# A change to a kernel

A Trainium2 kernel in raw Bass. Each change is traced through the code before it is run; then its result is given, and at the end why.

## The kernel

This version passes the check below. Parts that the changes do not touch are left out, as marked.

~~~python
from contextlib import ExitStack
import concourse.bass as bass
from concourse import mybir
from concourse.alu_op_type import AluOpType as ALU
F32 = mybir.dt.float32
F32R = mybir.dt.float32r
I32 = mybir.dt.int32
ACT = mybir.ActivationFunctionType
AX = mybir.AxisListType
P = 128
BANK = 512
SKIPS = 4
GATES = 4
I, F, G, O = range(GATES)
LN_EPS = 1e-5
LOG_EPS = 1e-8
SLOPE = 0.2
FLT_MAX = 3.4028234e38
BT = 4
GNN_SLOTS = 4
def loop(engine, first, end):
    return engine.bass.Fori(first, end, engines=(engine.engine,), hint_back_edge=True)
class LstmPhase:
    def __init__(self, p, batches, pairs, n_batch, items_before, f_before):
        self.p, self.batches, self.pairs = p, batches, pairs
# ... lines 26 to 45 left out
    for p, batches, pairs in ((1, 4, 4), (2, 8, 2), (3, 8, 2), (4, 16, 2)):
# ... lines 47 to 49 left out
def front(nc, hT_hi, hT_lo, ident, adj_sb, psum, x, adj, Wg0, bg0, Wg1, bg1, Wih, Whh, bih, bhh):
# ... lines 51 to 55 left out
    with ExitStack() as ctx:
        def sb(name, shape, dt=F32):
            return ctx.enter_context(nc.sbuf_tensor(name, shape, dt))
        def sem(name):
            return ctx.enter_context(nc.semaphore(name))
# ... lines 61 to 63 left out
        ones = sb("ones", [P, 1])
# ... lines 65 to 72 left out
        bias = sb("bias", [P, SKIPS * GATES])
# ... lines 74 to 103 left out
        CREDIT = 2
        hi_bt = hT_hi[:, :].rearrange("p (b t) -> p b t", t=P)
        lo_bt = hT_lo[:, :].rearrange("p (b t) -> p b t", t=P)
        def windows_at(ph, view, it, tile, t):
            first = (it * (2 * ph.pairs) + tile) * ph.batches
# ... lines 109 to 141 left out
        def _(pe):
# ... lines 143 to 151 left out
            for p in range(SKIPS):
                pe.wait_ge(w_loaded[p % 2], 32 * (p // 2 + 1))
                for j in range(2):
                    if p >= 1:
                        pe.wait_ge(w_lo_ready, 2 * (p - 1) + j + 1)
                    for g in range(GATES):
                        mm = pe.transpose(psum[:, 4 + j, g * P:(g + 1) * P], w_raw[:, p % 2, j, g, :], ident[:, :])
# ... lines 159 to 163 left out
            with loop(pe, 0, gnn_iters) as it:
                for s in range(GNN_SLOTS):
                    pe.wait_ge(x_loaded[s], it * 16 + 16)
                    for b in range(BT):
                        mm = pe.matmul(psum[:, 2 * s, b * P:(b + 1) * P], x_tile[s][:, b, :], adjT[:, :], start=True, stop=True)
                    mm.then_inc(ax_psum, 1)
                for s in range(GNN_SLOTS):
# ... lines 171 to 174 left out
                    for b in range(BT):
                        mm = pe.matmul(out[:, b * P:(b + 1) * P], axT[s][:, b * P:(b + 1) * P], wg0[:, :], start=False,
                                       stop=(b == BT - 1), skip_group_check=True)
                    mm.then_inc(h1_psum, 1)
                for s in range(GNN_SLOTS):
                    pe.wait_ge(h1_ready, it * GNN_SLOTS + s + 1)
                    for b in range(BT):
                        mm = pe.matmul(psum[:, 2 * s, b * P:(b + 1) * P], h1[s][:, b, :], adjT[:, :], start=True, stop=True)
# ... lines 183 to 189 left out
            for ph in phases:
                with loop(pe, 0, ph.iters) as it:
                    for tile, t, k, forgets in ph.body():
# ... lines 193 to 200 left out
                        for g in order:
# ... lines 202 to 205 left out
                            mm = pe.matmul(out, wl, xh, start=False, stop=(t == 0))
# ... lines 207 to 219 left out
        def _(act):
# ... lines 221 to 225 left out
            with loop(act, 0, gnn_iters) as it:
# ... lines 227 to 229 left out
                for s in range(GNN_SLOTS):
                    act.wait_ge(ah_psum, it * GNN_SLOTS + s + 1)
                    act.activation(ahT[s], psum[:, 2 * s, :], ACT.Copy).then_inc(ahT_ready, 1)
                for s in range(GNN_SLOTS):
                    act.wait_ge(h2_psum, it * GNN_SLOTS + s + 1)
                    cols = bass.ds(it * (GNN_SLOTS * TW) + s * TW, TW)
                    act.activation(hT_hi[:, cols], psum[:, 2 * s + 1, :], ACT.Relu).then_inc(h2_hi, 1)
            act.wait_ge(b_ready, 1)
            act.wait_ge(h1_ready, tiles)
            for ph in phases:
                with loop(act, 0, ph.iters) as it:
# ... lines 241 to 245 left out
                    for tile, t, k, forgets in ph.body():
# ... lines 247 to 249 left out
                        for g in ((I, G, O) if t == 0 else (F, I, G, O)):
                            act.wait_ge(gate_psum[g], nf if g == F else n + 1)
                            if g == O:
                                act.wait_ge(h_mul, n + (CREDIT - 1))
# ... lines 254 to 270 left out
        def _(dve):
            dve.memset(ones[:, :], 1.0).then_inc(ones_ready, 1)
            dve.memset(start[:, 0:1], 0.0).then_inc(h2_done, GNN_SLOTS)
            dve.memset(start[:, 1:2], 0.0).then_inc(gates_read, CREDIT)
            dve.memset(start[:, 2:3], 0.0).then_inc(h_done, CREDIT)
            dve.memset(start[:, 3:4], 0.0).then_inc(h_mul, CREDIT)
# ... lines 277 to 279 left out
            dve.tensor_tensor(b_sum[:, :], b_raw[:, 0, :], b_raw[:, 1, :], ALU.add).then_inc(b_summed, 1)
# ... lines 281 to 285 left out
            dve.tensor_copy(bias[:, :], psum[:, 2, 0:SKIPS * GATES]).then_inc(b_ready, 1)
# ... lines 287 to 302 left out
            for ph in phases:
                with loop(dve, 0, ph.iters) as it:
                    def place(tile, t, k):
# ... lines 306 to 309 left out
                    def split(tile, t, k):
                        n = it * ph.per_iter + (ph.items_before + k)
                        hi, lo, full = place(tile, t, k)
                        dve.wait_ge(h_mul, n + (CREDIT + 1))
# ... lines 314 to 317 left out
                    for tile, t, k, forgets in ph.body():
# ... lines 319 to 322 left out
                        if t > 0:
                            dve.wait_ge(f_ready, nf)
                            dve.tensor_tensor(c, c, gate[s][F][:, 0:ph.width], ALU.mult).then_inc(fc_done, 1)
# ... lines 326 to 330 left out
                        else:
# ... lines 332 to 334 left out
                            dve.tensor_tensor(c, c, i_g, ALU.add).then_inc(c_ready, 1)
# ... lines 336 to 339 left out
                        dve.tensor_tensor(h_full[s][:, 0:ph.width], gate[s][O][:, 0:ph.width], tanh_c[s][:, 0:ph.width],
                                          ALU.mult).then_inc(h_mul, 1)
# ... lines 342 to 347 left out
def back(nc, hT_hi, hT_lo, ident, adj_sb, psum, x, W_lin, W_val, a, W_out, src, dst, out):
# ... lines 349 to 351 left out
    HEADS, DH = a.shape
    E = src.shape[0]
    EC = E // P
    GROUP = P // HEADS
    groups = B // GROUP
    pairs = GROUP // BT // 2
    GT = 2 * pairs
    KEPT = 2 * pairs + 1
    kept_from = [(1 + g * pairs) % KEPT for g in range(groups)]
# ... lines 361 to 365 left out
    with ExitStack() as ctx:
        def sb(name, shape, dt=F32):
            return ctx.enter_context(nc.sbuf_tensor(name, shape, dt))
        def sem(name):
            return ctx.enter_context(nc.semaphore(name))
        x1_kept = sb("x1_kept", [P, KEPT * 2 * BT, P])
        room = sb("room", [P, 2 * EC * TW + 2 * TW])
        space, taken = [x1_kept[:, :, :].rearrange("p b d -> p (b d)")], [0]
        def part(width):
            taken[0] += width
            return space[0][:, taken[0] - width:taken[0]]
        edge_row_i = part(2 * E).bitcast(I32).rearrange("p (j e) -> p j e", j=2)
        edge_col_i = sb("edge_col_i", [P, 2, EC], I32)
        edge_row = part(2 * E).rearrange("p (j e) -> p j e", j=2)
        edge_col = sb("edge_col", [P, EC, 2])
        count_i = part(E).bitcast(I32)
        count = part(E)
        index_i = sb("index_i", [P, EC], I32)
        index = sb("index", [P, EC])
        key_row = part(E)
        key_col = sb("key_col", [P, EC])
        less = part(E)
        rank = sb("rank", [P, EC])
        permute = part(EC * E).rearrange("p (c e) -> p c e", c=EC)
        spread = part(2 * EC * P).rearrange("p (j c n) -> p j c n", j=2, c=EC)
        sorted_row = part(2 * E).rearrange("p (j e) -> p j e", j=2)
# ... lines 392 to 421 stand in the diff
        moments = sb("moments", [P, 2, BT, 2])
        var_eps = sb("var_eps", [P, 2, BT])
        rstd = sb("rstd", [P, 2, BT])
        minus_mean = sb("minus_mean", [P, 2, BT])
        shift = sb("shift", [P, 2, BT])
        taken[0] = 0
# ... lines 428 to 458 stand in the diff
            with loop(engine, 0, pairs - 1) as j:
                yield j, False
            yield pairs - 1, last
        @block.sync
        def _(sp):
            for s in range(2):
                sp.dma_start(x_res[:, s], x[s * BT:(s + 1) * BT].rearrange("b t d -> t b d")).then_inc(x_loaded[s], 16)
            with loop(sp, 0, tiles // 2 - 1) as it:
                for s in range(2):
                    sp.wait_ge(S["y_done"], 2 * it + s + 1)
                    sp.dma_start(x_res[:, s], x[bass.ds((2 * it + 2 + s) * BT, BT)].rearrange("b t d -> t b d")).then_inc(x_loaded[s], 16)
        @block.gpsimd
        def _(pool):
            for j, e in enumerate((src, dst)):
                pool.dma_start(edge_row_i[:, j, :], e.rearrange("(a e) -> a e", a=1).broadcast_to([P, E])).then_inc(S["rows_loaded"], 16)
# ... lines 474 to 496 stand in the diff
                    cols = bass.ds((k + s) * TW, TW)
# ... lines 498 to 504 stand in the diff
                with loop(pool, 0, pairs - (phase == "edges" and g == groups - 1)) as j:
                    if phase == "edges":
# ... lines 507 to 521 stand in the diff
                for c in range(EC):
                    pe.matmul(psum[:, 2, j * E:(j + 1) * E], spread[:, j, c, :], permute[:, c, :], start=(c == 0), stop=(c == EC - 1))
            for r in range(EC):
                for c in range(EC):
                    mm = pe.matmul(psum[:, 3, 2 * r:2 * r + 2], permute[:, c, r * P:(r + 1) * P], edge_col[:, c, :],
                                   start=(c == 0), stop=(c == EC - 1))
            mm.then_inc(S["rows_psum"], 1)
            pe.wait_ge(S["onehots"], 2)
            for c in range(EC):
# ... lines 531 to 540 stand in the diff
                    mm = pe.transpose(psum[:, T_BANK + s, b * P:(b + 1) * P], hsum[:, s, b, :], ident[:, :])
                mm.then_inc(S["t_psum"], 1)
            def turn_x1(k, s):
                pe.wait_ge(S["x1_done"], k + 1)
                for b in range(BT):
                    mm = pe.transpose(psum[:, T_BANK + s, b * P:(b + 1) * P], y[:, s, b, :], ident[:, :])
                mm.then_inc(S["xt_psum"], 1)
            def project(k, s, h):
                pe.wait_ge(S["xT_ready"], k + 1)
                pe.wait_ge(S["xv_ready"], 2 * k + (h + 1))
                for b in range(2):
# ... lines 552 to 574 stand in the diff
                project(k, 0, 0)
# ... lines 576 to 603 stand in the diff
                    out_c = psum[:, VG_BANK + 2 * s + c, :]
                    to = to_r[:, c * P:(c + 1) * P]
                    pe.matmul(out_c, to, hi_t[:, bass.ds(k * BT, BT), :], start=True, stop=False)
                    mm = pe.matmul(out_c, to, lo_t[:, bass.ds(k * BT, BT), :], start=False, stop=True)
                mm.then_inc(S["vg_psum"], 1)
            def sum_by_source(k, s):
                pe.wait_ge(S["va_ready"], k + 1)
                for b in range(BT):
                    for c in range(EC):
                        mm = pe.matmul(psum[:, YT_BANK + s, b * P:(b + 1) * P], va[:, s, c, b * P:(b + 1) * P],
                                       from_node[:, c, :], start=(c == 0), stop=(c == EC - 1))
                mm.then_inc(S["yt_psum"], 1)
            def output(k, s):
                pe.wait_ge(S["yT_ready"], k + 1)
                pe.wait_ge(S["o_read"], k + 1)
                for b in range(BT):
                    mm = pe.matmul(psum[:, O_BANK + s, b * P:(b + 1) * P], yT[:, s, b * P:(b + 1) * P], w_outT[:, :],
                                   start=True, stop=True)
                mm.then_inc(S["o_psum"], 1)
            def mix_pair(g, j, last):
                k = tile_of(g, j, 0)
                for s in range(2):
                    sum_by_source(k + s, s)
                if not last:
                    for s in range(2):
                        value_gather(tile_of(g, j, 2 + s), j, s)
                for s in range(2):
                    output(k + s, s)
            for s in range(2):
                turn_h(s, s)
            for s in range(2):
                turn_x1(s, s)
            mixed = 0
# ... lines 637 to 662 stand in the diff
                    pe.wait_ge(S["xT_ready"], min(started * GT + 2, tiles))
                    pe.wait_ge(S["xv_ready"], 2 * started * GT + CREDIT)
                    pe.wait_ge(S["row_copied"], started)
                    for s in range(2):
                        value_gather(tile_of(g, 0, s), 0, s)
                    for j, last in steps(pe, True):
                        mix_pair(g, j, last)
                    mixed += 1
        @block.scalar
        def _(act):
            act.wait_ge(S["eps_done"], 1)
            act.activation(log_adj[:, :], adj_edge[:, :], ACT.Ln).then_inc(S["log_done"], 1)
            def half_bank(h):
# ... lines 676 to 687 stand in the diff
            def copy_yT(g, j):
                for s in range(2):
                    act.wait_ge(S["yt_psum"], tile_of(g, j, s) + 1)
                    act.activation(yT[:, s, :], psum[:, YT_BANK + s, :], ACT.Copy).then_inc(S["yT_ready"], 1)
            def normalize_and_store(g, j):
# ... lines 693 to 709 stand in the diff
                if phase == "edges":
                    if g > 0:
                        act.wait_ge(S["below_max"], g)
                        act.activation(row_d[:, :], row_c[:, :], ACT.Exp).then_inc(S["exp_done"], 1)
                    for j, last in steps(act, g == groups - 1):
# ... lines 715 to 731 stand in the diff
                else:
                    copy_yT(g, 0)
                    for j, last in steps(act, True):
                        if not last:
                            copy_yT(g, j + 1)
                        normalize_and_store(g, j)
            for s in range(2):
                act.wait_ge(stored[s], 16 * (tiles // 2))
        @block.vector
        def _(dve):
            dve.memset(ones[:, :], 1.0).then_inc(S["ones_done"], 1)
            dve.memset(minus_half[:, :], -0.5).then_inc(S["ones_done"], 1)
            dve.memset(eps[:, :], LN_EPS).then_inc(S["ones_done"], 1)
# ... lines 745 to 758 stand in the diff
            for j in range(2):
                dve.tensor_copy(edge_col[:, :, j], edge_col_i[:, j, :]).then_inc(S["ecol_done"], 1)
            dve.wait_ge(S["iota_done"], 2)
            dve.tensor_copy(count[:, :], count_i[:, :]).then_inc(S["tables_f"], 1)
            dve.tensor_copy(index[:, :], index_i[:, :]).then_inc(S["tables_f"], 1)
            dve.wait_ge(S["tables_f"], 3)
            dve.wait_ge(S["ecol_done"], 2)
            dve.scalar_tensor_tensor(out=key_row[:, :], in0=edge_row[:, 0, :], scalar=float(E), in1=count[:, :],
                                     op0=ALU.mult, op1=ALU.add).then_inc(S["key_done"], 1)
            dve.scalar_tensor_tensor(out=key_col[:, :], in0=edge_col[:, :, 0], scalar=float(E), in1=index[:, :],
                                     op0=ALU.mult, op1=ALU.add).then_inc(S["key_done"], 1)
            for c in range(EC):
                for j in range(2):
                    dve.tensor_scalar(spread[:, j, c, :], ones[:, :], edge_col[:, c, j:j + 1], None, ALU.mult).then_inc(S["spreads"], 1)
            dve.wait_ge(S["key_done"], 2)
            for c in range(EC):
                if c:
                    dve.wait_ge(S["ranks"], c)
                dve.tensor_scalar(less[:, :], key_row[:, :], key_col[:, c:c + 1], 0.0, ALU.is_lt, ALU.add,
# ... lines 778 to 782 left out
            dve.tensor_copy(sorted_row, psum[:, 2, :].rearrange("p (j e) -> p j e", j=2)).then_inc(S["rows_ready"], 1)
            dve.tensor_copy(sorted_col[:, :, :], psum[:, 3, 0:2 * EC].rearrange("p (c j) -> p c j", j=2)).then_inc(S["rows_ready"], 1)
            dve.memset(same_f[:, 0:1], 0.0)
            dve.memset(same_b[:, E - 1:E], 0.0).then_inc(S["rows_ready"], 1)
            dve.wait_ge(S["rows_ready"], 3)
            for j in range(2):
                dve.tensor_scalar(at_node[:, j, :], sorted_row[:, j, :], index[:, 0:1], None, ALU.is_equal).then_inc(S["onehots"], 1)
# ... lines 790 to 792 left out
            op.then_inc(S["onehots"], 1)
            dve.wait_ge(S["onehots"], 3)
            dve.tensor_copy(to_r[:, :], at_node[:, 1, :])
            dve.tensor_tensor(ends[:, :], at_node[:, 0, :], at_node[:, 1, :], ALU.add)
            dve.tensor_tensor(same_f[:, 1:E], sorted_row[:, 0, 1:E], sorted_row[:, 0, 0:E - 1], ALU.is_equal)
            dve.tensor_tensor(same_b[:, 0:E - 1], sorted_row[:, 0, 1:E], sorted_row[:, 0, 0:E - 1], ALU.is_equal).then_inc(S["sames"], 1)
            dve.wait_ge(S["sames"], 1)
            for same, cap in ((same_f, row_a), (same_b, row_b)):
                dve.tensor_scalar(cap[:, :], same[:, :], 2.0, -1.0, ALU.mult, ALU.add).then_inc(S["shifted"], 1)
            dve.wait_ge(S["shifted"], 2)
            for sign, cap in ((row_a, cap_f), (row_b, cap_b)):
                dve.tensor_scalar(cap[:, :], sign[:, :], FLT_MAX, None, ALU.mult).then_inc(S["caps"], 1)
            dve.wait_ge(S["adj_psum"], 1)
            for c in range(EC):
                if c:
                    dve.wait_ge(S["adj_done"], c)
                dve.tensor_tensor_reduce(less[:, 0:P], psum[:, 4, c * P:(c + 1) * P], to_node[:, c, :], 1.0, 0.0,
                                         ALU.mult, ALU.add, rank[:, c:c + 1]).then_inc(S["adj_done"], 1)
            dve.wait_ge(S["adj_done"], EC)
            dve.tensor_scalar(adj_edge[:, :], rank[:, :], LOG_EPS, None, ALU.add).then_inc(S["eps_done"], 1)
# ... lines 813 to 833 stand in the diff
                dve.wait_ge(S["x1_kept_ready"], k + 1)
                if mixed:
                    dve.wait_ge(stored[s], mixed * (16 * pairs))
                dve.tensor_tensor(y[:, s], psum[:, T_BANK + s, :].rearrange("p (b d) -> p b d", b=BT), x_res[:, s],
                                  ALU.add).then_inc(S["y_done"], 1)
# ... lines 839 to 854 stand in the diff
                dve.wait_ge(S["max_b"], g + 1)
                dve.tensor_tensor(row_c[:, :], rows[:, :], row_b[:, :], SUB).then_inc(S["below_max"], 1)
                dve.wait_ge(S["exp_done"], g + 1)
                dve.tensor_tensor_scan(row_a[:, :], same_f[:, :], row_d[:, :], 0.0, ALU.mult, ALU.add).then_inc(S["sum_f"], 1)
                dve.wait_ge(S["sum_f"], g + 1)
                dve.tensor_tensor_scan(row_b[:, ::-1], cap_b[:, ::-1], row_a[:, ::-1], 0.0, ALU.min, ALU.max).then_inc(S["sum_b"], 1)
                dve.wait_ge(S["sum_b"], g + 1)
                dve.reciprocal(row_c[:, :], row_b[:, :]).then_inc(S["recip_done"], 1)
                dve.wait_ge(S["recip_done"], g + 1)
# ... lines 864 to 870 stand in the diff
                for c in range(EC):
                    w = attn[:, c, bass.ds(j * (2 * BT * HEADS) + (2 * ahead + s) * BT * HEADS, BT * HEADS)]
                    op = dve.tensor_tensor(va[:, s, c, :].rearrange("p (r d) -> p r d", d=DH),
                                           psum[:, VG_BANK + 2 * s + c, :].rearrange("p (r d) -> p r d", d=DH),
                                           w.unsqueeze(2).broadcast_to([P, BT * HEADS, DH]), ALU.mult)
                op.then_inc(S["va_ready"], 1)
            def mix_pair(g, j, last):
# ... lines 878 to 894 stand in the diff
            for s in range(2):
                keep(s, s, x1_kept[:, kept_from[0] * 2 * BT + s * BT:kept_from[0] * 2 * BT + (s + 1) * BT, :])
            mixed = 0
            for phase, g in phases:
                if phase == "edges":
                    if g > 0:
                        softmax(g - 1)
# ... lines 902 to 923 stand in the diff
                        softmax(g)
                else:
                    if g == groups - 1:
                        attention_out(g)
                    for s in range(2):
                        weight_values(tile_of(g, 0, s), 0, s, 0)
                    for j, last in steps(dve, True):
                        mix_pair(g, j, last)
                    mixed += 1
def program(nc, x, adj, Wg0, bg0, Wg1, bg1, Wih, Whh, bih, bhh, W_lin, W_val, a, W_out, src, dst, out):
    B = x.shape[0]
    with ExitStack() as ctx:
        hT_hi = ctx.enter_context(nc.sbuf_tensor("hT_hi", [P, B * P], F32R))
        hT_lo = ctx.enter_context(nc.sbuf_tensor("hT_lo", [P, B * P], F32R))
        ident = ctx.enter_context(nc.sbuf_tensor("ident", [P, P], F32))
        adj_sb = ctx.enter_context(nc.sbuf_tensor("adj_sb", [P, P], F32))
        psum = ctx.enter_context(nc.psum_tensor("psum", [P, 8, BANK], F32))
        front(nc, hT_hi, hT_lo, ident, adj_sb, psum, x, adj, Wg0, bg0, Wg1, bg1, Wih, Whh, bih, bhh)
        back(nc, hT_hi, hT_lo, ident, adj_sb, psum, x, W_lin, W_val, a, W_out, src, dst, out)
# ... lines 943 to 957 left out
~~~

## The check

Each version is built for the chip and then run in the instruction-level simulator with its race detector on. The run must end, and the outputs must be finite and agree with the reference within bounds. A version can fail by a data race, a semaphore race, a deadlock, NaN or inf, wrong values, a read of memory that it has not written, or a refusal by the build. The simulator fills memory that was never written with NaN and refuses most reads of bytes that still belong to an earlier tile.

## Change 1, to the kernel above

~~~diff
--- before.py
+++ after.py
@@ -392,30 +392,33 @@
         sorted_col = sb("sorted_col", [P, EC, 2])
         at_node = part(2 * E).rearrange("p (j e) -> p j e", j=2)
         to_r = sb("to_r", [P, E], F32R)
-        ends = sb("ends", [P, E])
+        ends = sb("ends", [P, E], F32R)
         from_node = sb("from_node", [P, EC, P])
         to_node = part(EC * P).rearrange("p (c n) -> p c n", c=EC)
         adj_edge = sb("adj_edge", [P, EC])
         log_adj = sb("log_adj", [P, EC])
-        log_diag = sb("log_diag", [P, EC, P])
+        log_diag = part(EC * P).rearrange("p (c e) -> p c e", c=EC)
+        log_row = sb("log_row", [P, E])
         same_f, same_b = sb("same_f", [P, E]), part(E)
         cap_f, cap_b = sb("cap_f", [P, E]), sb("cap_b", [P, E])
         ones = sb("ones2", [P, P])
         minus_half = sb("minus_half", [P, BT])
         eps = sb("eps", [P, BT])
         zero = sb("zero", [P, BT])
-        start = sb("start2", [P, 8])
+        START = 12
+        start = sb("start2", [P, START])
         w_nat = part(3 * P).rearrange("p (j d) -> p j d", j=3)
         w_qv = sb("w_qv", [P, 2 * P])
         w_outT = sb("w_outT", [P, P])
-        a_diag = sb("a_diag", [P, HEADS])
-        a_relu = sb("a_relu", [P, HEADS])
-        a_lin = sb("a_lin", [P, HEADS])
-        w_lin_a = sb("w_lin_a", [P, HEADS])
+        PAIR_ROWS = 2 * BT * HEADS
+        A_COL = PAIR_ROWS - HEADS
+        a_wide = sb("a_wide", [P, A_COL + P])
         space[0], taken[0] = room, 0
         hsum = part(2 * TW).rearrange("p (s b t) -> p s b t", s=2, b=BT)
-        relu_z = part(4 * E).rearrange("p (h b e) -> p h b e", h=2, b=2)
-        xq = part(4 * P).rearrange("p (h b d) -> p h b d", h=2, b=2)
+        leaky = part(4 * E).rearrange("p (h b e) -> p h b e", h=2, b=2)
+        row_b, row_c, row_d = (part(E) for n in "bcd")
+        xq_hi = sb("xq_hi", [P, 2, 2, P], F32R)
+        xq_lo = sb("xq_lo", [P, 2, 2, P], F32R)
         x_res = sb("x_res", [P, 2, BT, P])
         y = sb("y", [P, 2, BT, P])
         stats = sb("stats", [P, 2, BT, 6])
@@ -428,31 +431,30 @@
         va = part(2 * EC * TW).rearrange("p (s c w) -> p s c w", s=2, c=EC)
         yT = part(2 * TW).rearrange("p (s w) -> p s w", s=2)
         x1T = sb("x1T", [P, 2, TW])
-        node_score = sb("node_score", [P, P])
-        row_a, row_b, row_c, row_d = (sb(f"row_{n}", [P, E]) for n in "abcd")
+        row_a = sb("row_a", [P, E])
         attn = sb("attn", [P, EC, P])
-        score = sb("score", [P, EC, P])
         rows = sb("rows", [P, E])
         names = ("ones_done rows_loaded cols_loaded w_loaded a_loaded iota_done a_zero tables_f ranks permutes spreads rows_psum "
-                 "rows_ready onehots adj_psum adj_done eps_done log_done diag_done sames shifted caps wT_psum wT_ready "
-                 "ab_done wa_psum wa_ready key_done ecol_done "
-                 "hsum_ready t_psum y_done stats_done moments_done var_done rstd_done x1_done x1_kept_ready xt_psum xT_ready "
-                 "qv_psum xq_ready xv_hi_ready xv_ready z_psum rz_ready edges_psum ns_ready score_psum score_ready "
-                 "rows_turned row_copied max_f max_b below_max exp_done sum_f sum_b recip_done attn_row attn_psum attn_ready "
+                 "rows_ready onehots adj_psum adj_done eps_done log_done diag_done log_psum log_ready sames shifted caps wT_psum wT_ready "
+                 "key_done ecol_done "
+                 "hsum_ready t_psum y_done stats_done moments_done var_done rstd_done shift_done x1_done x1_kept_ready xt_psum xT_ready "
+                 "qv_psum xq_ready hi_ready xv_ready z_psum slope_ready leaky_ready edges_psum "
+                 "row_copied log_added max_f max_b below_max exp_done sum_f sum_b recip_done attn_row attn_psum attn_ready "
                  "vg_psum va_ready yt_psum yT_ready o_psum o_read stats2_done moments2_done var2_done rstd2_done shift2_done out_ready")
         S = {n: sem("b_" + n) for n in names.split()}
         x_loaded = [sem(f"b_x_loaded{s}") for s in range(2)]
         stored = [sem(f"b_stored{s}") for s in range(2)]
         CREDIT = 2
-        T_BANK, QV_BANK, Z_BANK, SCORE_BANK, ROW_BANK = 0, 2, 4, 6, 7
+        T_BANK, QV_BANK, Z_BANK, SCORE_BANK = 0, 2, 4, 6
         VG_BANK, YT_BANK, O_BANK = 0, 4, 6
-        NODE_COL = EC * P
+        ATTN_BANK = Z_BANK
         SUB = ALU.subtract
         block = ctx.enter_context(nc.Block())
         def bank2(b):
             return psum[:, b:b + 2, :]
         hi_t = hT_hi[:, :].rearrange("p (b d) -> p b d", d=P)
         lo_t = hT_lo[:, :].rearrange("p (b d) -> p b d", d=P)
+        score_banks = psum[:, SCORE_BANK:SCORE_BANK + 2, :].rearrange("p k c -> p (k c)")
         def tile_of(g, j, s):
             return g * GT + s + 2 * j
         def steps(engine, last):
@@ -474,23 +476,22 @@
                 pool.dma_start(edge_col_i[:, j, :], e.rearrange("(c p) -> p c", p=P), allow_slow_non_contiguous=True).then_inc(S["cols_loaded"], 16)
             for j, w in enumerate((W_lin, W_val, W_out)):
                 pool.dma_start(w_nat[:, j, :], w).then_inc(S["w_loaded"], 16)
-            pool.memset(a_diag[:, :], 0.0).then_inc(S["a_zero"], 1)
+            pool.memset(a_wide[:, :], 0.0).then_inc(S["a_zero"], 1)
             pool.iota(count_i[:, :], pattern=[[1, E]], base=0, channel_multiplier=0).then_inc(S["iota_done"], 1)
             pool.iota(index_i[:, :], pattern=[[P, EC]], base=0, channel_multiplier=1).then_inc(S["iota_done"], 1)
             pool.wait_ge(S["a_zero"], 1)
             for h in range(HEADS):
-                pool.dma_start(a_diag[h * DH:(h + 1) * DH, h:h + 1], a[h].rearrange("(d o) -> d o", o=1), allow_slow_non_contiguous=True).then_inc(S["a_loaded"], 16)
-            def rstd_of(s, ready, var_sem, done_sem, k, shifted=None):
+                pool.dma_start(a_wide[h * DH:(h + 1) * DH, A_COL + h:A_COL + h + 1], a[h].rearrange("(d o) -> d o", o=1), allow_slow_non_contiguous=True).then_inc(S["a_loaded"], 16)
+            def norm_factors(s, ready, var_sem, rstd_sem, shift_sem, k, credit=0):
                 pool.wait_ge(ready, k + 1)
-                if shifted:
-                    pool.wait_ge(S["out_ready"], k + (CREDIT - 1))
-                    pool.tensor_tensor(minus_mean[:, s, :], zero[:, :], moments[:, s, :, 0], SUB)
+                if credit:
+                    pool.wait_ge(S["out_ready"], k + (credit - 1))
+                pool.tensor_tensor(minus_mean[:, s, :], zero[:, :], moments[:, s, :, 0], SUB)
                 pool.tensor_tensor(var_eps[:, s, :], moments[:, s, :, 1], eps[:, :], ALU.add).then_inc(var_sem, 1)
                 pool.wait_ge(var_sem, k + 1)
-                pool.tensor_tensor(rstd[:, s, :], var_eps[:, s, :], minus_half[:, :], ALU.pow).then_inc(done_sem, 1)
-                if shifted:
-                    pool.wait_ge(done_sem, k + (CREDIT + 1))
-                    pool.tensor_tensor(shift[:, s, :], minus_mean[:, s, :], rstd[:, s, :], ALU.mult).then_inc(shifted, 1)
+                pool.tensor_tensor(rstd[:, s, :], var_eps[:, s, :], minus_half[:, :], ALU.pow).then_inc(rstd_sem, 1)
+                pool.wait_ge(rstd_sem, k + (credit + 1))
+                pool.tensor_tensor(shift[:, s, :], minus_mean[:, s, :], rstd[:, s, :], ALU.mult).then_inc(shift_sem, 1)
             def layer_norm_ahead(k):
                 for s in range(2):
                     pool.wait_ge(S["t_psum"], k + s + 1)
@@ -498,7 +499,7 @@
                     pool.tensor_tensor(hsum[:, s].rearrange("p b t -> p (b t)"), hT_hi[:, cols].bitcast(F32),
                                        hT_lo[:, cols].bitcast(F32), ALU.add).then_inc(S["hsum_ready"], 1)
                 for s in range(2):
-                    rstd_of(s, S["moments_done"], S["var_done"], S["rstd_done"], k + s)
+                    norm_factors(s, S["moments_done"], S["var_done"], S["rstd_done"], S["shift_done"], k + s)
             pool.wait_ge(S["diag_done"], EC)
             layer_norm_ahead(0)
             for phase, g in phases:
@@ -507,15 +508,13 @@
                         layer_norm_ahead(tile_of(g, j, 2))
                     else:
                         for s in range(2):
-                            rstd_of(s, S["moments2_done"], S["var2_done"], S["rstd2_done"], tile_of(g, j, s), S["shift2_done"])
+                            norm_factors(s, S["moments2_done"], S["var2_done"], S["rstd2_done"], S["shift2_done"], tile_of(g, j, s), CREDIT)
         @block.tensor
         def _(pe):
             pe.wait_ge(S["w_loaded"], 48)
             for j in range(3):
                 mm = pe.transpose(psum[:, 0, j * P:(j + 1) * P], w_nat[:, j, :], ident[:, :])
             mm.then_inc(S["wT_psum"], 1)
-            pe.wait_ge(S["ab_done"], 2)
-            pe.matmul(psum[:, 1, 0:HEADS], w_nat[:, 0, :], a_lin[:, :], start=True, stop=True).then_inc(S["wa_psum"], 1)
             pe.wait_ge(S["permutes"], EC)
             pe.wait_ge(S["spreads"], 2 * EC)
             for j in range(2):
@@ -531,10 +530,13 @@
                 mm = pe.matmul(psum[:, 4, c * P:(c + 1) * P], at_node[:, 0, c * P:(c + 1) * P], adj_sb[:, :], start=True, stop=True)
             mm.then_inc(S["adj_psum"], 1)
             pe.wait_ge(S["diag_done"], EC)
+            for c in range(EC):
+                mm = pe.matmul(psum[:, 5, c * P:(c + 1) * P], ones[:, :], log_diag[:, c, :], start=True, stop=True)
+            mm.then_inc(S["log_psum"], 1)
             pe.wait_ge(S["wT_ready"], 2)
-            pe.wait_ge(S["wa_ready"], 1)
-            pe.wait_ge(S["ab_done"], 2)
             pe.wait_ge(S["caps"], 2)
+            pe.wait_ge(S["log_ready"], 1)
+            pe.wait_ge(S["a_loaded"], 16 * HEADS)
             def turn_h(k, s):
                 pe.wait_ge(S["hsum_ready"], k + 1)
                 for b in range(BT):
@@ -552,23 +554,21 @@
                     mm = pe.matmul(psum[:, QV_BANK + h, b * 2 * P:(b + 1) * 2 * P], x1T[:, s, (2 * h + b) * P:(2 * h + b + 1) * P],
                                    w_qv[:, :], start=True, stop=True)
                 mm.then_inc(S["qv_psum"], 1)
-            def score_cols(j, s, b, base):
-                return psum[:, SCORE_BANK, bass.ds(j * (2 * BT * HEADS) + ((s * BT + b) * HEADS + base), HEADS)]
-            def node_scores(j, s):
-                for b in range(BT):
-                    pe.matmul(score_cols(j, s, b, NODE_COL), x1T[:, s, b * P:(b + 1) * P], w_lin_a[:, :],
-                              start=False, stop=True, skip_group_check=True)
             def gather(k, h):
                 pe.wait_ge(S["xq_ready"], 2 * k + (h + 1))
                 for b in range(2):
-                    mm = pe.matmul(psum[:, Z_BANK + h, b * E:(b + 1) * E], xq[:, h, b, :], ends[:, :], start=True, stop=True)
+                    z = psum[:, Z_BANK + h, b * E:(b + 1) * E]
+                    pe.matmul(z, xq_hi[:, h, b, :], ends[:, :], start=True, stop=False)
+                    mm = pe.matmul(z, xq_lo[:, h, b, :], ends[:, :], start=False, stop=True)
                 mm.then_inc(S["z_psum"], 1)
-            def edge_scores(k, j, s, h):
-                pe.wait_ge(S["rz_ready"], 2 * k + (h + 1))
+            def edge_scores(g, k, j, s, h):
+                pe.wait_ge(S["leaky_ready"], 2 * k + (h + 1))
+                if s == 0 and h == 0 and g > 0:
+                    pe.wait_ge(S["row_copied"], g)
                 for b in range(2):
-                    for c in range(EC):
-                        mm = pe.matmul(score_cols(j, s, 2 * h + b, c * P), relu_z[:, h, b, c * P:(c + 1) * P],
-                                       a_relu[:, :], start=False, stop=True, skip_group_check=True)
+                    n = s * BT + 2 * h + b
+                    mm = pe.matmul(score_banks[:, bass.ds(j * E, E)], a_wide[:, A_COL - n * HEADS:A_COL - n * HEADS + P],
+                                   leaky[:, h, b, :], start=(n == 0), stop=(n == 2 * BT - 1), skip_group_check=True)
                 return mm
             def edge_pair(g, j, last):
                 k, ahead = tile_of(g, j, 0), tile_of(g, j, 2)
@@ -576,28 +576,26 @@
                 project(k, 0, 1)
                 if not last:
                     turn_h(ahead, 0)
-                node_scores(j, 0)
                 gather(k, 0)
                 project(k + 1, 1, 0)
                 if not last:
                     turn_h(ahead + 1, 1)
                 gather(k, 1)
-                edge_scores(k, j, 0, 0)
+                edge_scores(g, k, j, 0, 0)
                 project(k + 1, 1, 1)
                 gather(k + 1, 0)
-                edge_scores(k, j, 0, 1)
-                node_scores(j, 1)
+                edge_scores(g, k, j, 0, 1)
                 gather(k + 1, 1)
-                edge_scores(k + 1, j, 1, 0)
+                edge_scores(g, k + 1, j, 1, 0)
                 if not last:
                     turn_x1(ahead, 0)
-                edge_scores(k + 1, j, 1, 1).then_inc(S["edges_psum"], 1)
+                edge_scores(g, k + 1, j, 1, 1).then_inc(S["edges_psum"], 1)
                 if not last:
                     turn_x1(ahead + 1, 1)
             def attention_by_edge(g):
                 pe.wait_ge(S["attn_row"], g + 1)
                 for c in range(EC):
-                    mm = pe.transpose(psum[:, ROW_BANK, c * P:(c + 1) * P], row_a[:, c * P:(c + 1) * P], ident[:, :])
+                    mm = pe.transpose(psum[:, ATTN_BANK, c * P:(c + 1) * P], row_a[:, c * P:(c + 1) * P], ident[:, :])
                 mm.then_inc(S["attn_psum"], 1)
             def value_gather(k, j, s):
                 for c in range(EC):
@@ -637,26 +635,13 @@
             for phase, g in phases:
                 if phase == "edges":
                     pe.wait_ge(S["o_read"], mixed * GT + CREDIT)
-                    for c in range(EC):
-                        pe.matmul(psum[:, SCORE_BANK, c * P:(c + 1) * P], log_diag[:, c, :], ones[:, :], start=(c == 0), stop=True,
-                                  skip_group_check=True)
                     for j, last in steps(pe, g == groups - 1):
                         edge_pair(g, j, last)
-                    pe.wait_ge(S["ns_ready"], g + 1)
-                    for c in range(EC):
-                        mm = pe.matmul(psum[:, SCORE_BANK, c * P:(c + 1) * P], ends[:, c * P:(c + 1) * P], node_score[:, :],
-                                       start=False, stop=True, skip_group_check=True)
-                    mm.then_inc(S["score_psum"], 1)
                     if g > 0:
                         attention_by_edge(g - 1)
                         pe.wait_ge(S["attn_ready"], g)
-                    pe.wait_ge(S["score_ready"], g + 1)
-                    for c in range(EC):
-                        mm = pe.transpose(psum[:, ROW_BANK, c * P:(c + 1) * P], score[:, c, :], ident[:, :])
-                    mm.then_inc(S["rows_turned"], 1)
                 else:
                     if g == groups - 1:
-                        pe.wait_ge(S["o_read"], mixed * GT + CREDIT)
                         attention_by_edge(g)
                         pe.wait_ge(S["attn_ready"], g + 1)
                     started = min(g + 2, groups)
@@ -676,12 +661,19 @@
                 return psum[:, QV_BANK + h, :].rearrange("p (b w) -> p b w", b=2)
             def query_and_value(k, h):
                 act.wait_ge(S["qv_psum"], 2 * k + (h + 1))
-                act.activation(xq[:, h], half_bank(h)[:, :, 0:P], ACT.Copy).then_inc(S["xq_ready"], 1)
-                act.activation(hi_t[:, bass.ds(k * BT + 2 * h, 2), :], half_bank(h)[:, :, P:2 * P], ACT.Copy).then_inc(S["xv_hi_ready"], 1)
-            def relu(k, h):
+                act.activation(xq_hi[:, h], half_bank(h)[:, :, 0:P], ACT.Copy)
+                act.activation(hi_t[:, bass.ds(k * BT + 2 * h, 2), :], half_bank(h)[:, :, P:2 * P], ACT.Copy).then_inc(S["hi_ready"], 1)
+            def slope_times(k, h):
                 act.wait_ge(S["z_psum"], 2 * k + (h + 1))
-                act.activation(relu_z[:, h], psum[:, Z_BANK + h, :].rearrange("p (b e) -> p b e", b=2),
-                               ACT.Relu).then_inc(S["rz_ready"], 1)
+                act.activation(leaky[:, h], psum[:, Z_BANK + h, :].rearrange("p (b e) -> p b e", b=2), ACT.Copy,
+                               scale=SLOPE).then_inc(S["slope_ready"], 1)
+            def normalize(s, row_of, shift_sem, done_sem, n):
+                act.wait_ge(shift_sem, n + 1)
+                for b in range(BT):
+                    op = act.activation(row_of(b), row_of(b), ACT.Identity, bias=shift[:, s, b:b + 1], scale=rstd[:, s, b:b + 1])
+                op.then_inc(done_sem, 1)
+            def normalize_x1(k, s):
+                normalize(s, lambda b: y[:, s, b, :], S["shift_done"], S["x1_done"], k)
             def x1_turned(k, s):
                 act.wait_ge(S["xt_psum"], k + 1)
                 act.activation(x1T[:, s, :], psum[:, T_BANK + s, :], ACT.Copy).then_inc(S["xT_ready"], 1)
@@ -693,17 +685,16 @@
                 for s in range(2):
                     k = tile_of(g, j, s)
                     first = kept_from[g] * 2 * BT + s * BT
-                    act.wait_ge(S["shift2_done"], k + 1)
-                    for b in range(BT):
-                        row = x1_kept[:, bass.ds(j * (2 * BT) + (first + b), 1), :].rearrange("p o d -> p (o d)")
-                        op = act.activation(row, row, ACT.Identity, bias=shift[:, s, b:b + 1], scale=rstd[:, s, b:b + 1])
-                    op.then_inc(S["out_ready"], 1)
+                    normalize(s, lambda b: x1_kept[:, bass.ds(j * (2 * BT) + (first + b), 1), :].rearrange("p o d -> p (o d)"),
+                              S["shift2_done"], S["out_ready"], k)
                 for s in range(2):
                     k = tile_of(g, j, s)
                     first = kept_from[g] * 2 * BT + s * BT
                     act.wait_ge(S["out_ready"], k + (CREDIT + 1))
                     act.dma_start(out[bass.ds(k * BT, BT)].rearrange("b t d -> t b d"),
                                   x1_kept[:, bass.ds(j * (2 * BT) + first, BT), :]).then_inc(stored[s], 16)
+            for s in range(2):
+                normalize_x1(s, s)
             for s in range(2):
                 x1_turned(s, s)
             for phase, g in phases:
@@ -715,17 +706,23 @@
                         k = tile_of(g, j, 0)
                         query_and_value(k, 0)
                         query_and_value(k, 1)
-                        relu(k, 0)
+                        slope_times(k, 0)
                         query_and_value(k + 1, 0)
-                        relu(k, 1)
+                        slope_times(k, 1)
                         query_and_value(k + 1, 1)
-                        relu(k + 1, 0)
-                        relu(k + 1, 1)
+                        slope_times(k + 1, 0)
+                        if not last:
+                            normalize_x1(tile_of(g, j, 2), 0)
+                        slope_times(k + 1, 1)
+                        if not last:
+                            normalize_x1(tile_of(g, j, 3), 1)
                         if not last:
                             for s in range(2):
                                 x1_turned(tile_of(g, j, 2 + s), s)
-                    act.wait_ge(S["rows_turned"], g + 1)
-                    act.activation(rows[:, :], psum[:, ROW_BANK, 0:E], ACT.Copy).then_inc(S["row_copied"], 1)
+                    act.wait_ge(S["edges_psum"], (g + 1) * pairs)
+                    for j in range(pairs):
+                        op = act.activation(rows[j * PAIR_ROWS:(j + 1) * PAIR_ROWS, :], score_banks[0:PAIR_ROWS, j * E:(j + 1) * E], ACT.Copy)
+                    op.then_inc(S["row_copied"], 1)
                     if g == groups - 1:
                         act.wait_ge(S["below_max"], g + 1)
                         act.activation(row_d[:, :], row_c[:, :], ACT.Exp).then_inc(S["exp_done"], 1)
@@ -745,14 +742,9 @@
             dve.memset(zero[:, :], 0.0).then_inc(S["ones_done"], 1)
             for n, freed in enumerate((S["t_psum"], S["x1_kept_ready"], S["xv_ready"], S["o_read"], S["out_ready"], S["rstd2_done"])):
                 dve.memset(start[:, n:n + 1], 0.0).then_inc(freed, CREDIT)
-            dve.wait_ge(S["a_loaded"], 16 * HEADS)
-            dve.tensor_scalar(a_lin[:, :], a_diag[:, :], SLOPE, None, ALU.mult).then_inc(S["ab_done"], 1)
-            dve.tensor_scalar(a_relu[:, :], a_diag[:, :], 1.0 - SLOPE, None, ALU.mult).then_inc(S["ab_done"], 1)
             dve.wait_ge(S["wT_psum"], 1)
             dve.tensor_copy(w_qv[:, :], psum[:, 0, 0:2 * P]).then_inc(S["wT_ready"], 1)
             dve.tensor_copy(w_outT[:, :], psum[:, 0, 2 * P:3 * P]).then_inc(S["wT_ready"], 1)
-            dve.wait_ge(S["wa_psum"], 1)
-            dve.tensor_copy(w_lin_a[:, :], psum[:, 1, 0:HEADS]).then_inc(S["wa_ready"], 1)
             dve.wait_ge(S["rows_loaded"], 32)
             dve.tensor_copy(edge_row, edge_row_i).then_inc(S["tables_f"], 1)
             dve.wait_ge(S["cols_loaded"], 32)
@@ -813,21 +805,17 @@
             dve.wait_ge(S["log_done"], 1)
             for c in range(EC):
                 dve.tensor_scalar(log_diag[:, c, :], ident[:, :], log_adj[:, c:c + 1], None, ALU.mult).then_inc(S["diag_done"], 1)
+            dve.wait_ge(S["log_psum"], 1)
+            dve.tensor_copy(log_row[:, :], psum[:, 5, 0:E]).then_inc(S["log_ready"], 1)
             def moments_of(s, tile_rows, st_sem, mo_sem, n):
                 for b in range(BT):
                     op = dve.bn_stats(stats[:, s, b, :], tile_rows(b))
                 op.then_inc(st_sem, 1)
                 dve.wait_ge(st_sem, n + 1)
-                dve.memset(start[:, 7:8], 0.0)
+                dve.memset(start[:, START - 1:START], 0.0)
                 for b in range(BT):
                     op = dve.bn_aggr(moments[:, s, b, :], stats[:, s, b, :])
                 op.then_inc(mo_sem, 1)
-            def normalize(s, rstd_sem, n):
-                dve.wait_ge(rstd_sem, n + 1)
-                for b in range(BT):
-                    op = dve.tensor_scalar(y[:, s, b, :], y[:, s, b, :], moments[:, s, b, 0:1], rstd[:, s, b:b + 1],
-                                           SUB, ALU.mult)
-                return op
             def residual_and_moments(k, s, mixed, x_count):
                 dve.wait_ge(S["t_psum"], k + (CREDIT + 1))
                 dve.wait_ge(x_loaded[s], x_count)
@@ -839,16 +827,23 @@
                 dve.wait_ge(S["y_done"], k + 1)
                 moments_of(s, lambda b: y[:, s, b, :], S["stats_done"], S["moments_done"], k)
             def keep(k, s, place):
-                normalize(s, S["rstd_done"], k).then_inc(S["x1_done"], 1)
                 dve.wait_ge(S["x1_done"], k + 1)
                 dve.tensor_copy(place, y[:, s]).then_inc(S["x1_kept_ready"], 1)
-            def value_lo(k, h):
-                dve.wait_ge(S["xv_hi_ready"], 2 * k + (h + 1))
+            def query_and_value_lo(k, h):
+                dve.wait_ge(S["hi_ready"], 2 * k + (h + 1))
+                dve.tensor_tensor(xq_lo[:, h], psum[:, QV_BANK + h, :].rearrange("p (b w) -> p b w", b=2)[:, :, 0:P],
+                                  xq_hi[:, h].bitcast(F32), SUB).then_inc(S["xq_ready"], 1)
                 cols = bass.ds(k * BT + 2 * h, 2)
                 dve.tensor_tensor(lo_t[:, cols, :], psum[:, QV_BANK + h, :].rearrange("p (b w) -> p b w", b=2)[:, :, P:2 * P],
                                   hi_t[:, cols, :].bitcast(F32), SUB).then_inc(S["xv_ready"], 1)
+            def leaky_relu(k, h):
+                dve.wait_ge(S["slope_ready"], 2 * k + (h + 1))
+                dve.tensor_tensor(leaky[:, h], psum[:, Z_BANK + h, :].rearrange("p (b e) -> p b e", b=2), leaky[:, h],
+                                  ALU.max).then_inc(S["leaky_ready"], 1)
             def softmax(g):
                 dve.wait_ge(S["row_copied"], g + 1)
+                dve.tensor_tensor(rows[:, :], rows[:, :], log_row[:, :], ALU.add).then_inc(S["log_added"], 1)
+                dve.wait_ge(S["log_added"], g + 1)
                 dve.tensor_tensor_scan(row_a[:, :], cap_f[:, :], rows[:, :], -FLT_MAX, ALU.min, ALU.max).then_inc(S["max_f"], 1)
                 dve.wait_ge(S["max_f"], g + 1)
                 dve.tensor_tensor_scan(row_b[:, ::-1], cap_b[:, ::-1], row_a[:, ::-1], -FLT_MAX, ALU.min, ALU.max).then_inc(S["max_b"], 1)
@@ -864,7 +859,7 @@
                 dve.tensor_tensor(row_a[:, :], row_d[:, :], row_c[:, :], ALU.mult).then_inc(S["attn_row"], 1)
             def attention_out(g):
                 dve.wait_ge(S["attn_psum"], g + 1)
-                dve.tensor_copy(attn[:, :, :], psum[:, ROW_BANK, 0:EC * P].rearrange("p (c r) -> p c r", c=EC)).then_inc(S["attn_ready"], 1)
+                dve.tensor_copy(attn[:, :, :], psum[:, ATTN_BANK, 0:EC * P].rearrange("p (c r) -> p c r", c=EC)).then_inc(S["attn_ready"], 1)
                 dve.wait_ge(S["attn_ready"], g + 1)
             def weight_values(k, j, s, ahead):
                 dve.wait_ge(S["vg_psum"], k + 1)
@@ -878,17 +873,19 @@
                 if not last:
                     for s in range(2):
                         weight_values(tile_of(g, j, 2 + s), j, s, 1)
+                first = [kept_from[g] * 2 * BT + s * BT for s in range(2)]
                 for s in range(2):
                     k = tile_of(g, j, s)
+                    place = x1_kept[:, bass.ds(j * (2 * BT) + first[s], BT), :]
                     dve.wait_ge(S["o_psum"], k + 1)
-                    first = kept_from[g] * 2 * BT + s * BT
-                    place = x1_kept[:, bass.ds(j * (2 * BT) + first, BT), :]
                     dve.tensor_tensor(place, psum[:, O_BANK + s, :].rearrange("p (b d) -> p b d", b=BT), place,
                                       ALU.add).then_inc(S["o_read"], 1)
+                for s in range(2):
+                    k = tile_of(g, j, s)
                     dve.wait_ge(S["rstd2_done"], k + (CREDIT - 1))
                     dve.wait_ge(S["o_read"], k + (CREDIT + 1))
-                    dve.memset(start[:, 7:8], 0.0)
-                    moments_of(s, lambda b: x1_kept[:, bass.ds(j * (2 * BT) + (first + b), 1), :].rearrange("p o d -> p (o d)"),
+                    dve.memset(start[:, START - 2:START - 1], 0.0)
+                    moments_of(s, lambda b: x1_kept[:, bass.ds(j * (2 * BT) + (first[s] + b), 1), :].rearrange("p o d -> p (o d)"),
                                S["stats2_done"], S["moments2_done"], k)
             for s in range(2):
                 residual_and_moments(s, s, 0, 16)
@@ -902,22 +899,24 @@
                     for j, last in steps(dve, g == groups - 1):
                         k, ahead = tile_of(g, j, 0), tile_of(g, j, 2)
                         over = isinstance(j, int)
-                        for s in range(2):
-                            value_lo(k + s, 0)
-                            if s == 0:
-                                value_lo(k + s, 1)
-                            if not last:
-                                residual_and_moments(ahead + s, s, mixed, (j + 1) * 16 + (g * pairs * 16 + 16))
                         if not last:
                             at = kept_from[g + 1] * 2 * BT if over else j * (2 * BT) + (kept_from[g] + 1) * 2 * BT
+                        query_and_value_lo(k, 0)
+                        query_and_value_lo(k, 1)
+                        leaky_relu(k, 0)
+                        if not last:
+                            residual_and_moments(ahead, 0, mixed, (j + 1) * 16 + (g * pairs * 16 + 16))
+                        query_and_value_lo(k + 1, 0)
+                        leaky_relu(k, 1)
+                        if not last:
+                            residual_and_moments(ahead + 1, 1, mixed, (j + 1) * 16 + (g * pairs * 16 + 16))
+                        query_and_value_lo(k + 1, 1)
+                        leaky_relu(k + 1, 0)
+                        if not last:
                             keep(ahead, 0, x1_kept[:, bass.ds(at, BT), :])
-                        value_lo(k + 1, 1)
+                        leaky_relu(k + 1, 1)
                         if not last:
                             keep(ahead + 1, 1, x1_kept[:, bass.ds(at + BT, BT), :])
-                    dve.wait_ge(S["edges_psum"], (g + 1) * pairs)
-                    dve.tensor_copy(node_score[:, :], psum[:, SCORE_BANK, NODE_COL:NODE_COL + P]).then_inc(S["ns_ready"], 1)
-                    dve.wait_ge(S["score_psum"], g + 1)
-                    dve.tensor_copy(score[:, :, :], psum[:, SCORE_BANK, 0:EC * P].rearrange("p (c r) -> p c r", c=EC)).then_inc(S["score_ready"], 1)
                     if g > 0:
                         attention_out(g - 1)
                     if g == groups - 1:
~~~

### Trace

1. Hunks in order.
   - Buffers: `ends` becomes F32R. `log_diag` moves into x1_kept's space. `log_row`, `a_wide`, `xq_hi` and `xq_lo` are new. `leaky` replaces `relu_z`. `row_b/c/d` move into `room`. `start` widens to 12.
   - Semaphores and banks: names change; ROW_BANK goes, ATTN_BANK is 4, and scores take banks 6 and 7.
   - Pool: `norm_factors` always makes `shift`.
   - PE: the a_lin matmul and node scores go; a log-row matmul goes into bank 5; z is split hi/lo; scores accumulate through `a_wide`.
   - ACT: xq_hi, slope, x1 normalisation, row copy.
   - DVE: lo parts, max, log add, and a reordered mix_pair.

2. Shapes. `psum[:, 2, j * E:(j + 1) * E]` with j up to 1 fits 512 columns at E=256, so EC=2. HEADS is not printed. HEADS=4 gives GROUP 32, pairs 4, PAIR_ROWS 32, and pairs*E = 1024, exactly two score banks. HEADS=8 would give KEPT 5. The trace takes 4, which the two-bank layout suggests.

3. Does the x1_kept space still hold its parts? In columns: 512+512+256+256+256+256 = 2048, permute 2560, spread 3072, sorted_row 3584, at_node 4096, to_node 4352, log_diag 4608, same_b 4864, w_nat 5248. The space is 9*1024 = 9216, so it fits. `log_diag` is last read by PE before `log_psum`; DVE waits `log_psum` before `keep` writes x1_kept. For standalone SBUF, xq_hi/lo add 4 KiB, log_row 1 KiB and a_wide 624 B, while row_b/c/d, log_diag, score and node_score give back about 5.5 KiB. Growth is negligible.

4. Room: hsum 0–1023, leaky 1024–2047, row_b 2048–2303, row_c to 2559, row_d to 2815, of 3072. After `taken[0] = 0`, va covers 0–2047 and yT 2048–3071. Can softmax overwrite yT while PE reads it? softmax follows mix on DVE, and mix waited `o_psum` for both last tiles, so the yT reads have finished. ACT's `row_d` waits `below_max`, later still. In the other direction, yT is written after `yt_psum`, after `va_ready`, a DVE increment later in FIFO than the last row_c/row_d read. Closed both ways.

5. leaky reuse. `slope_times(k+1, 0)` waits z_psum 2k+3, from `gather(k+1, 0)`, issued on PE after `edge_scores(k, 0)`. The other half and the next pair follow the same pattern. Z bank: ACT reads, then DVE after `slope_ready`, and PE writes again only after a `leaky_ready` wait. The Trainium skill's PSUM page makes simultaneous access by two engines to one bank an error; these waits separate all three.

6. xq_hi/xq_lo. ACT writes xq_hi with no increment of its own, but the next ACT instruction raises `hi_ready`, on a strict FIFO. DVE then writes xq_lo and raises `xq_ready`; PE waits 2k+h+1. Rewriting half 0 waits for `project(k+1,1,0)`, issued after `gather(k,0)`; half 1 waits for `project(k+1,1,1)`, after `gather(k,1)`. The QV bank is freed by `xv_ready`, raised after both DVE reads. `ends` holds 0, 1 or 2, exact in F32R; hi and lo both meet it in one accumulation.

7. Score arithmetic. A_COL=28, a_wide 156 columns. For n, the slice starts at 28-4n, so head h lands in output row 4n+h; n=0 takes 28..155, n=7 takes 0..127. The other rows add zero. start at n=0 and stop at n=7. Pair 1's start clears bank 6's bits while pair 0 sits finished in columns 0–255. Does that lose pair 0? The Trainium skill's PSUM page says bits are cleared, not data, and no later matmul of that group adds to pair 0. Values: max(z, 0.2z) equals 0.2z + 0.8 relu(z).

8. Row copy. ACT waits edges_psum 4(g+1), then copies partitions 0–31 of columns 256j into rows 32j..32j+31: starts 0, 32, 64, 96, filling 128. The row order is 4n+h inside pair j, the old column order. PE's next score start waits `row_copied` g; output in mix waits `row_copied` started. ACT overwrites `rows` only after `below_max` g, after DVE's last read of them.

9. Log row. ones.T times a diagonal gives log_adj per column on every partition, 256 columns in bank 5. DVE copies after `log_psum`; PE waits `log_ready` before gathers use bank 5. `rows += log_row` is followed by a `log_added` wait.

10. ATTN_BANK 4. Before attention_by_edge(g-1), PE's last edge_scores waited the leaky reads of bank 4. In the last mix the `o_read` wait was removed; does ACT still read YT in bank 4? The previous mix's output waited `yT_ready`, raised after those reads, so nothing remains. `attn_ready` protects the bank afterwards.

11. shift/rstd sharing. Pool overwrites shift for the next tile after `moments_done`, which follows DVE's residual, PE's turn_h and turn_x1, and `x1_done`; ACT has finished. On entry to mix, DVE's keep waited `x1_done`. On return to edges, residual waits stored[s], later than that slot's normalisation. rstd2_done carries 2 credits and is waited at k+3; rstd_done carries none and is waited at k+1.

12. Deadlock, middle pair. PE: project(k), turn_h(ahead), gather(k,0), project(k+1,0), turn_h(ahead+1), gather(k,1). DVE's residual(ahead) needs only turn_h(ahead) and Pool's hsum; it follows leaky(k,0), which needs gather(k,0), and es(k,0) then passes. ACT normalize_x1(ahead) sits after slope(k+1,0) and needs residual(ahead), already passed. keep(ahead) precedes leaky(k+1,1) and needs that normalisation only. es(k+1,1) then runs. No cycle. The first tiles are normalised before x1_turned; the last pair skips all ahead work. In mix, both outputs come before any moments, and PE waits on no moments.

13. Removed setup waits: ab_done and wa_ready guarded deleted buffers; PE now waits `a_loaded` 16*HEADS before reading a_wide, whose memset precedes its DMAs through `a_zero`. Bank 0 keeps its wT_ready wait. Start columns 10 and 11 miss the credit columns 0–5.

14. Weighing: no fault remains. The riskiest access is row_b/c/d over yT, closed by DVE's `dve.wait_ge(S["o_psum"], k + 1)` and by `yt_psum` following `va_ready`. What is left is HEADS, which is unprinted, and builder checks on the shifted-partition copy. The forecast is a pass.

Verdict before the run: it passes the check (chance of passing: 83 in 100).

### Result

The version passed the check.

## Why change 1 passed

A near version failed with a data race:

~~~text
RaceCondition: Single-core race (core 0)
READ(a_wide) without proper synchronization with prior op WRITE(a_wide) that updates b_a_loaded to 16, but this READ only waited on b_a_loaded >= 0. The prior op is SDMA packets on SWDGE queue 0 (qPoolDynamic) engines 0,1,2,3,4,5,6,7,8,9,10,11,12,13,14,15 (#15 on engine 0).
Prior Instruction I-3466 :  PL DMACopy wait:S[b_a_zero]>=1 out=[dt.float32@a_wide_set+28:[[156, 32], [1, 1]]] in=[dt.float32@L1_gnn_a_set:[[1, 32], [1, 1]]] queue=qPoolDynamic mode=Copy oob_is_err=True cce_op=AluOpType.bypass single_packet=False ant_dge_precooked=False  update:S[b_a_loaded]+=16
[cut]
~~~

From that version to this one:

~~~diff
--- before.py
+++ after.py
@@ -537,4 +537,5 @@
             pe.wait_ge(S["caps"], 2)
             pe.wait_ge(S["log_ready"], 1)
+            pe.wait_ge(S["a_loaded"], 16 * HEADS)
             def turn_h(k, s):
                 pe.wait_ge(S["hsum_ready"], k + 1)
~~~

The change removes the DVE block that waited for `a`: `dve.wait_ge(S["a_loaded"], 16 * HEADS)` and the two `ab_done` increments. PE's `ab_done` waits, which carried that order on, go with it. PE now reads the DMA's destination directly: `edge_scores` takes slices of `a_wide` as a matmul operand. The weights arrive by one Pool DMA per head, each adding 16 to `b_a_loaded`. The line that orders them is `pe.wait_ge(S["a_loaded"], 16 * HEADS)`, placed ahead of the edge work.

The near version differs by that line alone. Its message reports a READ of `a_wide` that "only waited on b_a_loaded >= 0" against I-3466, a Pool DMACopy into `a_wide` at offset 28 that raises the semaphore to 16. Offset 28 is `A_COL + h` for h=0, so the named pair is the first head's load. The row width 156 gives `7 * HEADS + 128`, hence HEADS=4 and a full count of 64.

The deciding rule comes from the message and the code: the engine that reads a DMA's destination must be ordered after that DMA's completion, for example by its own wait on the increment or, as `ab_done` did before, by a signal from an engine that had waited. The Trainium skill's DMA page agrees that only the full increment shows that the data has landed. Pool's `a_zero` wait orders the memset before the loads and nothing on PE.

On a chip. No chip run of this version is shown, and a pass in the simulator leaves that open.

The trace in hindsight. Step 13 decided it: PE "now waits `a_loaded` 16*HEADS before reading a_wide", which is the line the near version lacks. Step 14 ranked another access, `row_b/c/d` over `yT`, as the riskiest; no run tests that ranking.

Step 12 is false in "DVE's residual(ahead) needs only turn_h(ahead) and Pool's hsum". The code also waits on `x1_kept_ready`, on `x_loaded[s]`, and, once `mixed` is nonzero, on `stored[s]`. The pass shows that these waits end as well.

Step 2 took HEADS=4 as a guess; the printed width 156 confirms it. The pass settles step 14's open doubt about the builder and the copies to shifted partitions, for the build and simulator only.

To carry over. When a change deletes a preparing copy and lets another engine read the DMA's destination directly, check that the new reader is still ordered after the loads' full count, here 16 for each head, by its own wait or, for example, by a signal from an engine that waited for it.
